# A change to a kernel

A Trainium2 kernel in Tile for eight cores. Each change is traced through the code before it is run; then its result is given, and at the end why.

## The inputs

From the reference program:

~~~python
kernel_name = 'mk_audio_tower_d1_tok_audfeat1024_r4_a91889'
~~~

The reference program's inputs, by name, type and shape, before any split over the cores:

~~~text
x: bfloat16 [64, 125, 256]
L0_tok_h0: bfloat16 [8]
L0_attn_Wq: bfloat16 [256, 256]
L0_attn_bq: bfloat16 [256]
L0_attn_Wk: bfloat16 [256, 256]
L0_attn_bk: bfloat16 [256]
L0_attn_Wv: bfloat16 [256, 256]
L0_attn_bv: bfloat16 [256]
L0_attn_Wo: bfloat16 [256, 256]
L0_attn_bo: bfloat16 [256]
L0_ffn_w_router: bfloat16 [256, 8]
L0_ffn_w1: bfloat16 [8, 256, 1024]
L0_ffn_b1: bfloat16 [8, 1024]
L0_ffn_w2: bfloat16 [8, 1024, 256]
L0_ffn_b2: bfloat16 [8, 256]
~~~

## The kernel

This version passes the check below.

~~~python
import numpy as np
import ml_dtypes
import concourse.bass as bass
import concourse.tile as tile
from concourse import mybir
from concourse.kernels.custom_comms.mesh import tile_mesh_allgather_device
from concourse.libnrt import PhysicalAddress, get_dma_mask_from_physical, logical_to_physical_core_id
BF = mybir.dt.bfloat16
F32 = mybir.dt.float32
U32 = mybir.dt.uint32
ACT = mybir.ActivationFunctionType
ALU = mybir.AluOpType
AX = mybir.AxisListType
GROUPS = [list(range(8))]
NB = 8
T = 125
S1 = 66
S = 36
NT = NB * S
C = 96
NC3 = 3
D = 256
H = 16
E = 8
HID = 1024
CAP = 768
SL = 104
NEG = -3.0e38
def input_shard_spec():
    return {"x": (("core_a", "core_b", "hbm"), None, None)}
def _consts():
    bf = ml_dtypes.bfloat16
    parts = {}
    off = 0
    def put(name, arr):
        nonlocal off
        a = np.zeros((128, arr.shape[1]), np.float32)
        a[: arr.shape[0]] = arr
        parts[name] = (off, arr.shape[1], a)
        off += arr.shape[1]
    put("ident", np.eye(128))
    idg = np.tile(np.concatenate([np.eye(C), np.zeros((C, 1))], 1), (1, NC3 * E)).astype(bf)
    put("lt", (np.arange(C)[:, None] < np.arange(C)[None, :]).astype(np.float32))
    put("iota1", np.tile(np.arange(1, 129)[None, :], (128, 1)))
    eo = np.zeros((128, 64))
    eo[:, 0:16] = 1
    eo[:, 48:64] = 1
    put("eo", eo)
    slopes = np.array([1.0 / ((2.0**8) ** (1.0 / H)) ** (k + 1) for k in range(H)], np.float32)
    hi = slopes.astype(bf).astype(np.float32)
    lo = (slopes - hi).astype(bf).astype(np.float32)
    sl = np.zeros((12, C))
    kp = np.zeros((12, 2, 4, 3, S))
    for c in range(3):
        for hf in range(2):
            r = 2 * (c * 2 + hf)
            heads = hf * 8 + (C * c + np.arange(C)) // S
            sl[r] = hi[heads]
            sl[r + 1] = lo[heads]
            kp[r : r + 2, hf, :, c, :] = np.arange(S)
    kb = np.concatenate([sl, kp.reshape(12, -1)], axis=1).astype(bf)
    cb = np.concatenate([p[2] for p in parts.values()], axis=1).astype(bf)
    offs = {k: (v[0], v[1]) for k, v in parts.items()}
    cf = np.zeros((128, 12), np.float32)
    p = np.arange(128)
    for h in range(8):
        cf[:, h] = 0.25 * (p // 16 == h)
    cf[:, 8] = 1e-5
    pm = np.zeros((8, 8, C), np.float32)
    for q in range(8):
        pm[q, :q, :] = 1.0
    cm = np.zeros((S1, 2 * (S1 + T) + T + S), np.float32)
    rr, ll = np.arange(32) // 8, np.arange(32) % 8
    rsel = (np.arange(S1)[None, :] % 4 == rr[:, None]).astype(np.float32)
    tsel = ((np.arange(T)[None, :] + 6 - 2 * rr[:, None]) % 8 == ll[:, None]).astype(np.float32)
    cm[0:32, 0:S1] = rsel
    cm[0:32, S1 : S1 + T] = tsel
    d = np.arange(T)[None, :] - 2 * np.arange(S1)[:, None] + 6
    band = ((d >= 0) & (d < 8)).astype(np.float32)
    cm[:, S1 + T : S1 + T + T] = band
    cm[:, S1 + T + T : S1 + T + T + S] = band[0:S, 0:S1].T
    return cb, offs, cf, pm, cm.astype(bf), kb, idg
def kernel(tc, ins, outs):
    nc = tc.nc
    cb_np, co, cf_np, pm_np, cm_np, kb_np, idg_np = _consts()
    cb_d = nc.inline_tensor(cb_np, name="cb_const")
    cf_d = nc.inline_tensor(cf_np, name="cf_const")
    pm_d = nc.inline_tensor(pm_np, name="pm_const")
    kb_d = nc.inline_tensor(kb_np, name="kb_const")
    idg_d = nc.inline_tensor(idg_np, name="idg_const")
    cm_d = nc.inline_tensor(cm_np, name="cm_const")
    out_flat = outs[0].rearrange("b s d -> (b s) d")
    import contextlib
    with contextlib.ExitStack() as es:
        cp = es.enter_context(tc.sbuf_pool(name="const", bufs=1))
        wk = es.enter_context(tc.sbuf_pool(name="work", bufs=1))
        rot = es.enter_context(tc.sbuf_pool(name="rot", bufs=3))
        accp = es.enter_context(tc.psum_pool(name="acc", bufs=1))
        psw = es.enter_context(tc.psum_pool(name="psw", bufs=2))
        pss = es.enter_context(tc.psum_pool(name="pss", bufs=4))
        def wps(shape, dt=F32):
            return psw.tile(shape, dt, name="w", tag="w")
        def sps(shape, dt=F32):
            return pss.tile(shape, dt, name="s", tag="s")
        h0c = cp.tile([32, 1], BF, name="h0c")
        h0 = ins["L0_tok_h0"]
        nc.scalar.dma_start(out=h0c[:], in_=h0[:].unsqueeze(0).to_broadcast([4, 8]).unsqueeze(2))
        cm = cp.tile([S1, cm_np.shape[1]], BF, name="cm")
        nc.sync.dma_start(out=cm[:], in_=cm_d[:, :])
        x_sb = cp.tile([T, NB, D], BF, name="x_sb")
        xr = ins["x"].rearrange("b t d -> t b d")
        nc.sync.dma_start(out=x_sb[:, 0:4, :], in_=xr[:, 0:4, :])
        nc.scalar.dma_start(out=x_sb[:, 4:8, :], in_=xr[:, 4:8, :])
        nc.scalar.preload_act_table_set("natural_log_exp_and_others")
        cb = cp.tile([128, cb_np.shape[1]], BF, name="cb")
        nc.sync.dma_start(out=cb[:], in_=cb_d[:, :])
        rows = cp.tile([72, 128], BF, name="rows")
        cf = cp.tile([128, 12], F32, name="cf")
        nc.gpsimd.dma_start(out=cf[:], in_=cf_d[:, :])
        for k, nm in enumerate(["bq", "bk", "bv", "bo"]):
            nc.gpsimd.dma_start(
                out=rows[64 + 2 * k : 66 + 2 * k, :],
                in_=ins["L0_attn_" + nm].rearrange("(c p) -> c p", p=128),
            )
        def K(name):
            o, n = co[name]
            return cb[:, o : o + n]
        ident = K("ident")
        def load_w(name, eng):
            t = cp.tile([128, 2, D], BF, name=name)
            eng.dma_start(out=t[:], in_=ins[name].rearrange("(k p) n -> p k n", p=128))
            return t
        kb = cp.tile([12, kb_np.shape[1]], BF, name="kb")
        nc.gpsimd.dma_start(out=kb[:], in_=kb_d[:, :])
        wq = load_w("L0_attn_Wq", nc.sync)
        wk_ = load_w("L0_attn_Wk", nc.sync)
        nc.sync.dma_start(out=rows[0:64, :], in_=ins["L0_ffn_b1"].rearrange("e (c p) -> (e c) p", p=128))
        wv = load_w("L0_attn_Wv", nc.sync)
        wo = load_w("L0_attn_Wo", nc.sync)
        wr = cp.tile([128, 2, E], BF, name="wr")
        nc.gpsimd.dma_start(out=wr[:], in_=ins["L0_ffn_w_router"].rearrange("(k p) e -> p k e", p=128))
        bo = cp.tile([1, D], BF, name="bo")
        nc.sync.dma_start(out=bo[:], in_=ins["L0_attn_bo"][:].unsqueeze(0))
        b2 = cp.tile([E, D], BF, name="b2")
        nc.sync.dma_start(out=b2[:], in_=ins["L0_ffn_b2"][:, :])
        idg_t = cp.tile([C, NC3, E, C + 1], BF, name="idg")
        nc.sync.dma_start(out=idg_t[:].rearrange("p c e n -> p (c e n)"), in_=idg_d[:, :])
        pid = nc.sync.partition_id()
        pm = cp.tile([8, C], F32, name="pm")
        nc.sync.dma_start(out=pm[:], in_=pm_d[bass.ds(pid, 1), :, :].rearrange("o r c -> (o r) c"))
        w1 = []
        w2 = []
        for e in range(E):
            a = cp.tile([128, 2, HID], BF, name=f"w1_{e}")
            nc.sync.dma_start(out=a[:], in_=ins["L0_ffn_w1"][e].rearrange("(k p) n -> p k n", p=128))
            b = cp.tile([128, 8, D], BF, name=f"w2_{e}")
            nc.sync.dma_start(out=b[:], in_=ins["L0_ffn_w2"][e].rearrange("(k p) n -> p k n", p=128))
            w1.append(a)
            w2.append(b)
        ones = cp.tile([128, 128], BF, name="ones")
        nc.vector.memset(ones[:], 1.0)
        wide = cp.tile([128, 512], BF, name="wide")
        nc.vector.memset(wide[:], 0.0)
        mpad = cp.tile([T, C + S + C], BF, name="mpad")
        nc.vector.memset(mpad[:], 0.0)
        onesd = cp.tile([128, 128], BF, name="onesd")
        nc.vector.memset(onesd[:], 1.0 / D)
        p_sb = cp.tile([C, NB, 3, 2, 64], BF, name="p_sb")
        nc.gpsimd.memset(p_sb[:, :, :, 0, S:64], 0.0)
        v_sb = cp.tile([128, 2, NB, 128], BF, name="v_sb")
        for par in range(2):
            vz = v_sb[:, par, :, :].rearrange("p b (j w) -> p (b j) w", w=32)
            nc.gpsimd.memset(vz[:, :, 16 - 16 * par : 32 - 16 * par], 0.0)
        lg = cp.tile([C, NC3, 16], F32, name="lg")
        nc.gpsimd.memset(lg[:], NEG)
        top2 = cp.tile([C, NC3, 8], F32, name="top2")
        nc.gpsimd.memset(top2[:], NEG)
        hand = contextlib.ExitStack()
        hand.enter_context(tc.manual_schedule(engines={mybir.EngineType.PE, mybir.EngineType.DVE, mybir.EngineType.Activation}))
        def warm(n):
            t = wps([128, 512])
            for _ in range(n):
                nc.tensor.matmul(t[:], ones[:], wide[:], start=True, stop=True, skip_group_check=True)
        warm(6)
        lh = wk.tile([32, S1 + S1], BF, name="lh")
        h0f = wk.tile([32, 1], F32, name="h0f")
        nc.vector.tensor_copy(h0f[:], h0c[:])
        nc.vector.tensor_scalar(lh[:], cm[0:32, 0 : 2 * S1], h0f[:, 0:1], None, ALU.mult)
        nm0 = wk.tile([T, 4], F32, name="nm0")
        nm1 = wk.tile([T, 4], F32, name="nm1")
        nmb = wk.tile([T, NB], BF, name="nmb")
        a_ps = wps([S1, T + S])
        nc.tensor.matmul(a_ps[:, 0:T], lh[:, 0:S1], cm[0:32, S1 : S1 + T], start=True, stop=True, skip_group_check=True)
        nc.tensor.matmul(a_ps[:, T : T + S], lh[:, S1 : 2 * S1], cm[0:32, 0:S], start=False, stop=True, skip_group_check=True)
        a12 = wk.tile([S1, T + S], BF, name="a12")
        nc.vector.tensor_tensor(a12[:], a_ps[:], cm[:, S1 + T : S1 + T + T + S], ALU.mult)
        warm(2)
        mt_ps = wps([T, S])
        nc.tensor.matmul(mt_ps[:], a12[:, 0:T], a12[:, T : T + S], start=True, stop=True)
        nc.vector.tensor_reduce(nm0[:, 0:2], x_sb[:, 0:2, :], axis=AX.X, op=ALU.add)
        nc.vector.tensor_copy(mpad[:, C : C + S], mt_ps[:])
        mt = mpad[:, C : C + S]
        nc.vector.tensor_reduce(nm0[:, 2:4], x_sb[:, 2:4, :], axis=AX.X, op=ALU.add)
        nc.vector.tensor_scalar(nmb[:, 0:4], nm0[:], -1.0 / D, None, ALU.mult)
        for b in range(4, 8):
            junk = rot.tile([T, D], BF, name="junk")
            nc.scalar.activation(junk[:], x_sb[:, b, :], ACT.Copy, scale=-1.0 / D, accum_out=nm1[:, b - 4 : b - 3])
        nc.vector.tensor_copy(nmb[:, 4:8], nm1[:])
        warm(2)
        accA = accp.tile([C, 2, D], F32, name="accA")
        accB = accp.tile([C, 2, D], F32, name="accB")
        def acc(c):
            return accA[:, c, :] if c < 2 else accB[:, 0, :]
        def lgp(c):
            return accB[:, 1, E * c : E * c + E]
        def residual(c):
            first = c != 1
            for b in range(NB):
                o = S * b - C * c
                if o <= -S or o >= C:
                    continue
                nc.tensor.matmul(acc(c), mpad[:, C - o : 2 * C - o], x_sb[:, b, :], start=first, stop=False, skip_group_check=True)
                first = False
        def keep_busy(n):
            for _ in range(n):
                nc.tensor.matmul(accB[:, 1, 32:D], ones[:, 0:C], wide[:, 0 : D - 32], start=False, stop=False, skip_group_check=True)
        HN = NT // 2
        xT = wk.tile([128, 2, NT], BF, name="xT")
        hTb = wk.tile([128, 2, NT], BF, name="hTb")
        hT = [sps([128, 2, 4, S]) for _ in range(2)]
        var_ps = [sps([128, HN]) for _ in range(2)]
        sqs = [rot.tile([128, 2, HN], BF, name="sq") for _ in range(2)]
        def tokens(g):
            for bb in range(4):
                for k in range(2):
                    nc.tensor.matmul(
                        hT[g][:, k, bb, :], x_sb[:, 4 * g + bb, 128 * k : 128 * k + 128], mt,
                        start=(bb + k == 0), stop=False, skip_group_check=True,
                    )
        def centre(g):
            for bb in range(4):
                b = 4 * g + bb
                for k in range(2):
                    nc.tensor.matmul(hT[g][:, k, bb, :], nmb[:, b : b + 1].to_broadcast([T, 128]), mt, start=False, stop=True, skip_group_check=True)
            nc.scalar.activation(sqs[g][:].rearrange("p k s -> p (k s)"), hT[g][:].rearrange("p k b s -> p (k b s)"), ACT.Square)
        def variance(g):
            for k in range(2):
                nc.tensor.matmul(var_ps[g][:], onesd[:], sqs[g][:, k, :], start=(k == 0), stop=(k == 1))
        lnv = [rot.tile([128, HN], F32, name="lnv") for _ in range(2)]
        rstd = [rot.tile([128, HN], F32, name="rstd") for _ in range(2)]
        def normalise(g):
            nc.scalar.activation(rstd[g][:], lnv[g][:], ACT.Exp, scale=-0.5)
            nc.vector.tensor_tensor(
                xT[:, :, HN * g : HN * g + HN],
                hT[g][:].rearrange("p k b s -> p k (b s)"),
                rstd[g][:].unsqueeze(1).to_broadcast([128, 2, HN]),
                ALU.mult,
            )
        tokens(0)
        tokens(1)
        centre(0)
        centre(1)
        variance(0)
        residual(2)
        nc.scalar.activation(lnv[0][:], var_ps[0][:], ACT.Ln, bias=cf[:, 8:9])
        variance(1)
        residual(0)
        residual(1)
        bias_ps = wps([128, 72], BF)
        nc.tensor.transpose(bias_ps[:], rows[:], ident[0:72, 0:72])
        bias = cp.tile([128, 72], F32, name="bias")
        nc.vector.tensor_copy(bias[:], bias_ps[:])
        bvo = cp.tile([128, 4], BF, name="bvo")
        nc.vector.tensor_copy(bvo[:], bias[:, 68:72])
        normalise(0)
        nc.scalar.activation(lnv[1][:], var_ps[1][:], ACT.Ln, bias=cf[:, 8:9])
        normalise(1)
        for g in range(2):
            nc.scalar.activation(hTb[:, :, HN * g : HN * g + HN], hT[g][:].rearrange("p k b s -> p k (b s)"), ACT.Copy)
        wrm = wps([128, 2, E])
        for k in range(2):
            nc.tensor.matmul(wrm[:, 0, :], onesd[:], wr[:, k, :], start=(k == 0), stop=(k == 1))
        wrc = cp.tile([128, 2, E], F32, name="wrc")
        nc.vector.tensor_tensor(wrc[:], wr[:], wrm[:, 0:1, :].to_broadcast([128, 2, E]), ALU.subtract)
        wrs = cp.tile([128, 2, 2, E], BF, name="wrs")
        nc.vector.tensor_copy(wrs[:, 0, :, :], wrc[:])
        nc.vector.tensor_tensor(wrs[:, 1, :, :], wrc[:], wrs[:, 0, :, :], ALU.subtract)
        wot_ps = wps([128, 2, 2, 128], BF)
        for i in range(2):
            for j in range(2):
                nc.tensor.transpose(wot_ps[:, j, i, :], wo[:, i, 128 * j : 128 * j + 128], ident)
        wot = cp.tile([128, 2, D], BF, name="wot")
        nc.scalar.activation(wot[:], wot_ps[:].rearrange("p j i n -> p j (i n)"), ACT.Copy)
        s_ps = []
        def open_scores(i):
            hf = i % 2
            s_ = sps([C, 4, 3, S])
            s_ps.append(s_)
            nc.tensor.matmul(
                s_[:].rearrange("p b c k -> p (b c k)"), kb[:, 0:C], kb[:, C + 432 * hf : C + 432 * hf + 432],
                start=True, stop=False, skip_group_check=True,
            )
        qT = wk.tile([128, 2, NT], BF, name="qT")
        kT = wk.tile([128, 2, NT], BF, name="kT")
        qbd = wk.tile([128, 2, NB, 8, S], BF, name="qbd")
        def project(w, hf):
            p_ = wps([128, NT])
            for k in range(2):
                nc.tensor.matmul(p_[:], w[:, k, 128 * hf : 128 * hf + 128], xT[:, k, :], start=(k == 0), stop=(k == 1))
            return p_
        def spread(h, eng):
            o = qbd[:, :, :, h, :]
            i = qT[:].rearrange("p f (b s) -> p f b s", b=NB)
            if eng is nc.scalar:
                nc.scalar.activation(o, i, ACT.Copy, scale=cf[:, h : h + 1])
            else:
                eng.tensor_scalar(o, i, cf[:, h : h + 1], None, ALU.mult)
        def scores(i):
            g, hf = i // 2, i % 2
            for bb in range(4):
                b = 4 * g + bb
                q2 = qbd[:, hf, b, :, :].rearrange("p h s -> p (h s)")
                for c in range(3):
                    nc.tensor.matmul(
                        s_ps[i][:, bb, c, :], q2[:, C * c : C * c + C], kT[:, hf, S * b : S * b + S],
                        start=False, stop=False, skip_group_check=True,
                    )
            nm = rot.tile([C, 12], BF, name="nmax")
            s3 = s_ps[i][:].rearrange("p b c k -> p (b c) k")
            nc.vector.tensor_reduce(nm[:], s3, axis=AX.X, op=ALU.max, negate=True)
            return nm
        def expo(i, nm):
            g, hf = i // 2, i % 2
            s3 = s_ps[i][:].rearrange("p b c k -> p (b c) k")
            nc.tensor.matmul(s3, ident[0:C, 0:C], nm[:].unsqueeze(2).to_broadcast([C, 12, S]), start=False, stop=True, skip_group_check=True)
            nc.scalar.activation(
                p_sb[:, 4 * g : 4 * g + 4, :, hf, 0:S].rearrange("p b c k -> p (b c) k"), s3, ACT.Exp
            )
        v_ps = []
        def values(g):
            v_ = wps([128, 4, 128])
            v_ps.append(v_)
            for bb in range(4):
                b = 4 * g + bb
                for k in range(2):
                    for hf in range(2):
                        nc.tensor.matmul(
                            v_[64 * hf : 64 * hf + S, bb, :],
                            xT[:, k, S * b : S * b + S],
                            wv[:, k, 128 * hf : 128 * hf + 128],
                            start=(k == 0), stop=(k == 1), skip_group_check=True,
                        )
        def keep_values(g, hf, par, eng):
            r = slice(64 * hf, 64 * hf + S)
            o = v_sb[r, par, 4 * g : 4 * g + 4, :].rearrange("p b (j w) -> p b j w", w=32)[:, :, :, 16 * par : 16 * par + 16]
            i = v_ps[g][r, :, :].rearrange("p b (j w) -> p b j w", w=32)[:, :, :, 16 * par : 16 * par + 16]
            if eng is nc.scalar:
                nc.scalar.activation(o, i, ACT.Copy)
            else:
                nc.vector.tensor_copy(o, i)
        pt_sb = wk.tile([128, NB, 288], BF, name="pt_sb")
        pt_ps = {}
        def turn_p(i):
            pt_ps[i] = sps([128, 2, 288], BF)
            for bb in range(2):
                for c in range(3):
                    src = p_sb[:, 2 * i + bb, c, :, :].rearrange("p h k -> p (h k)")[:, 0 : 64 + S]
                    nc.tensor.transpose(pt_ps[i][0 : 64 + S, bb, C * c : C * c + C], src, ident[0:C, 0:C])
        def keep_p(i, eng):
            o = pt_sb[0 : 64 + S, 2 * i : 2 * i + 2, :]
            if eng is nc.scalar:
                nc.scalar.activation(o, pt_ps[i][0 : 64 + S, :, :], ACT.Copy)
            else:
                nc.vector.tensor_copy(o, pt_ps[i][0 : 64 + S, :, :])
        oeo, _ = co["eo"]
        ctx = wk.tile([128, 2, NB, S], BF, name="ctx")
        xds = {}
        def context(g):
            tiles = xds[g] = []
            for hf in range(2):
                xd = (wps if g == 0 else sps)([128, 2, 4, S])
                tiles.append(xd)
                r = slice(64 * hf, 64 * hf + S)
                for j in range(4):
                    for par in range(2):
                        h = 2 * j + par
                        nc.tensor.matmul(
                            xd[32 * j : 32 * j + 32, 0, :, :],
                            cb[r, oeo + 32 * par : oeo + 32 * par + 32],
                            pt_sb[r, 4 * g : 4 * g + 4, S * h : S * h + S],
                            start=(par == 0), stop=(par == 1), skip_group_check=True,
                        )
            for hf in range(2):
                xd = tiles[hf]
                r = slice(64 * hf, 64 * hf + S)
                for bb in range(4):
                    b = 4 * g + bb
                    for j in range(4):
                        for par in range(2):
                            h = 2 * j + par
                            nc.tensor.matmul(
                                xd[32 * j : 32 * j + 32, 1, bb, :],
                                v_sb[r, par, b, 32 * j : 32 * j + 32],
                                pt_sb[r, b, S * h : S * h + S],
                                start=(par == 0), stop=(par == 1), skip_group_check=True,
                            )
        def keep_context(g):
            for hf in range(2):
                xd = xds[g][hf]
                lden = rot.tile([128, 4, S], F32, name="lden")
                nc.scalar.activation(lden[:], xd[:, 0, :, :], ACT.Ln)
                rden = rot.tile([128, 4, S], F32, name="rden")
                nc.scalar.activation(rden[:], lden[:], ACT.Exp, scale=-1.0)
                nc.vector.tensor_tensor(ctx[:, hf, 4 * g : 4 * g + 4, :], xd[:, 1, :, :], rden[:], ALU.mult)
        p_ = project(wq, 0)
        nc.scalar.activation(qT[:, 0, :], p_[:], ACT.Identity, bias=bias[:, 64:65])
        p_ = project(wq, 1)
        nc.vector.tensor_scalar(qT[:, 1, :], p_[:], bias[:, 65:66], None, ALU.add)
        for h in range(6):
            spread(h, nc.vector)
        spread(7, nc.gpsimd)
        for hf in range(2):
            p_ = project(wk_, hf)
            nc.scalar.activation(kT[:, hf, :], p_[:], ACT.Identity, bias=bias[:, 66 + hf : 67 + hf])
            if hf == 0:
                spread(6, nc.scalar)
        for i in range(4):
            open_scores(i)
        values(0)
        values(1)
        for g in range(2):
            for hf in range(2):
                for par in range(2):
                    if g + hf + par < 3:
                        keep_values(g, hf, par, nc.scalar)
        wow_ps = wps([128, 2, E])
        for i in range(2):
            for j in range(2):
                for v in range(2):
                    nc.tensor.matmul(wow_ps[:, i, :], wot[:, j, 128 * i : 128 * i + 128], wrs[:, v, j, :], start=(j == 0 and v == 0), stop=(j == 1 and v == 1), skip_group_check=True)
        wow = cp.tile([128, 2, E], BF, name="wow")
        nc.vector.tensor_copy(wow[:], wow_ps[:])
        lb_ps = wps([C, E])
        n = 0
        for k in range(2):
            for l, r in ((0, wow[:, k, :]), (2, wrs[:, 0, k, :]), (2, wrs[:, 1, k, :])):
                nc.tensor.matmul(lb_ps[:], bvo[:, l + k : l + k + 1].to_broadcast([128, C]), r, start=(n == 0), stop=(n == 5))
                n += 1
        lb = cp.tile([C, E], F32, name="lb")
        nc.vector.tensor_copy(lb[:], lb_ps[:])
        for c in range(NC3):
            for k in range(2):
                nc.tensor.matmul(lgp(c), hTb[:, k, C * c : C * c + C], wr[:, k, :], start=False, stop=False, skip_group_check=True)
        def output_bias(c):
            nc.tensor.matmul(acc(c), ones[0:1, 0:C], bo[:], start=False, stop=False, skip_group_check=True)
            for k in range(2):
                nc.tensor.matmul(acc(c), bvo[:, k : k + 1].to_broadcast([128, C]), wo[:, k, :], start=False, stop=False, skip_group_check=True)
        n0 = scores(0)
        n1 = scores(1)
        n2 = scores(2)
        expo(0, n0)
        n3 = scores(3)
        expo(1, n1)
        keep_values(1, 1, 1, nc.vector)
        output_bias(0)
        expo(2, n2)
        turn_p(0)
        turn_p(1)
        keep_p(0, nc.vector)
        expo(3, n3)
        keep_p(1, nc.vector)
        output_bias(1)
        context(0)
        turn_p(2)
        turn_p(3)
        keep_p(2, nc.vector)
        keep_p(3, nc.vector)
        output_bias(2)
        context(1)
        ctxf = ctx[:].rearrange("p h b s -> p h (b s)")
        xn = wk.tile([C, NC3, D], BF, name="xn")
        nmr = wk.tile([C, NC3], F32, name="nmr")
        stats = wk.tile([C, NC3, 6], F32, name="stats")
        mv = wk.tile([C, NC3, 2], F32, name="mv")
        ln2 = wk.tile([C, NC3], F32, name="ln2")
        rs2 = wk.tile([C, NC3], F32, name="rs2")
        mx = wk.tile([C, NC3, 8], F32, name="mx")
        rep = wk.tile([C, NC3, 16], F32, name="rep")
        selb = wk.tile([C, NC3, E], BF, name="selb")
        q1 = wk.tile([C, NC3, E], F32, name="q1")
        q1b = wk.tile([C, NC3, E], BF, name="q1b")
        olt, _ = co["lt"]
        lt = cb[0:C, olt : olt + C]
        oio, _ = co["iota1"]
        iota1 = cb[0:C, oio : oio + SL]
        pk = wk.tile([C, NC3, E, SL], BF, name="pk")
        def out_proj(c):
            for k in range(2):
                nc.tensor.matmul(acc(c), ctxf[:, k, C * c : C * c + C], wo[:, k, :], start=False, stop=(k == 1), skip_group_check=True)
        def route():
            nc.vector.tensor_tensor(
                lg[:, :, 0:E], accB[:, 1, 0 : NC3 * E].rearrange("p (c e) -> p c e", c=NC3),
                lb[:].unsqueeze(1).to_broadcast([C, NC3, E]), ALU.add,
            )
            for c in range(NC3):
                nc.vector.max(mx[:, c, :], lg[:, c, 0:E])
            stat(2)
            nc.vector.tensor_copy(top2[:, :, 0:2], mx[:, :, 0:2])
            for c in range(NC3):
                nc.vector.match_replace(rep[:, c, :], top2[:, c, :], lg[:, c, :], 3.0e38)
            nc.vector.tensor_scalar(selb[:], rep[:, :, 0:E], 1.0e38, None, ALU.is_gt)
            stat(1)
        def logits_attn(c):
            for k in range(2):
                nc.tensor.matmul(lgp(c), ctxf[:, k, C * c : C * c + C], wow[:, k, :], start=False, stop=False, skip_group_check=True)
        def stat(c):
            nc.vector.bn_stats(stats[:, c, :], acc(c))
            nc.vector.bn_aggr(mv[:, c, :], stats[:, c, :])
        def scale2(lo, hi):
            nc.scalar.activation(ln2[:, lo:hi], mv[:, lo:hi, 1], ACT.Ln, bias=cf[0:C, 8:9])
            nc.scalar.activation(rs2[:, lo:hi], ln2[:, lo:hi], ACT.Exp, scale=-0.5)
        def norm2(lo, hi):
            nc.vector.scalar_tensor_tensor(nmr[:, lo:hi], mv[:, lo:hi, 0], -1.0, rs2[:, lo:hi], ALU.mult, ALU.mult)
            for c in range(lo, hi):
                nc.scalar.activation(xn[:, c, :], acc(c), ACT.Identity, bias=nmr[:, c : c + 1], scale=rs2[:, c : c + 1])
        def place():
            pos = wps([C, NC3, E])
            n = 0
            for c in range(NC3):
                for m in range(c + 1):
                    nc.tensor.matmul(pos[:, c, :], lt if m == c else ones[0:C, 0:C], selb[:, m, :], start=(n == 0), stop=(n == 5), skip_group_check=True)
                    n += 1
            nc.vector.scalar_tensor_tensor(q1[:], pos[:], 1.0, selb[:], ALU.add, ALU.mult)
        def one_hot(dst, q, c, eng, lo, hi):
            if eng is nc.gpsimd:
                for e in range(lo, hi):
                    eng.tensor_scalar(dst[:, c, e, :], iota1, q[:, c, e : e + 1], None, ALU.is_equal)
                return
            eng.tensor_tensor(
                dst[:, c, lo:hi, :],
                iota1.unsqueeze(1).to_broadcast([C, hi - lo, SL]),
                q[:, c, lo:hi].unsqueeze(2).to_broadcast([C, hi - lo, SL]),
                ALU.is_equal,
            )
        keep_context(0)
        out_proj(0)
        stat(0)
        keep_context(1)
        scale2(0, 1)
        for c in range(NC3):
            logits_attn(c)
        out_proj(2)
        out_proj(1)
        idle = sps([128, 512])
        def rest_busy(n):
            for _ in range(n):
                nc.tensor.matmul(idle[:], ones[:], wide[:], start=True, stop=True, skip_group_check=True)
        rest_busy(4)
        route()
        scale2(1, 3)
        place()
        cnt_ps = wps([1, E])
        for c in range(NC3):
            nc.tensor.matmul(cnt_ps[:], ones[0:C, 0:1], selb[:, c, :], start=(c == 0), stop=(c == 2))
        rest_busy(3)
        cnt = wk.tile([1, E], F32, name="cnt")
        nc.vector.tensor_copy(cnt[:], cnt_ps[:])
        norm2(0, 1)
        norm2(1, 3)
        for c in range(NC3):
            one_hot(pk, q1, c, nc.vector, 0, 2)
        for c in range(NC3):
            one_hot(pk, q1, c, nc.gpsimd, 6, 8)
        for c in range(NC3):
            one_hot(pk, q1, c, nc.vector, 2, 5)
        cmx = wk.tile([1, 1], mybir.dt.int32, name="cmx")
        nc.vector.tensor_reduce(cmx[:], cnt[:], axis=AX.X, op=ALU.max)
        cnts = wk.tile([8, E], F32, name="cnts")
        tile_mesh_allgather_device(tc, cnts[:], cnt[:], "R p f -> S (R p) f", replica_groups=GROUPS)
        idg = idg_t[:]
        gkb = idg[:, :, :, C]
        gate = wk.tile([C, NC3, E], F32, name="gate")
        def gates():
            ex = wk.tile([C, NC3, E], F32, name="ex")
            nmx = wk.tile([C, NC3], F32, name="nmx")
            nc.vector.scalar_tensor_tensor(nmx[:], mx[:, :, 0], -1.0, rs2[:], ALU.mult, ALU.mult)
            for c in range(NC3):
                nc.scalar.activation(ex[:, c, :], lg[:, c, 0:E], ACT.Exp, bias=nmx[:, c : c + 1], scale=rs2[:, c : c + 1])
            nc.vector.tensor_tensor(ex[:], ex[:], selb[:], ALU.mult)
            gs = wk.tile([C, NC3], F32, name="gs")
            nc.vector.tensor_reduce(gs[:], ex[:], axis=AX.X, op=ALU.add)
            nc.vector.reciprocal(gs[:], gs[:])
            nc.vector.tensor_tensor(gate[:], ex[:], gs[:].unsqueeze(2).to_broadcast([C, NC3, E]), ALU.mult)
        def capacity():
            pre_ps = wps([C, E])
            nc.tensor.matmul(pre_ps[:], pm[:], cnts[:], start=True, stop=True)
            gpos = wk.tile([C, NC3, E], F32, name="gpos")
            nc.vector.tensor_tensor(gpos[:], q1[:], pre_ps[:].unsqueeze(1).to_broadcast([C, NC3, E]), ALU.add)
            nc.vector.scalar_tensor_tensor(gkb, gpos[:], float(CAP) + 0.5, gate[:], ALU.is_lt, ALU.mult)
        def gate_bias():
            gT_ps = wps([E, NT], BF)
            for c in range(NC3):
                nc.tensor.transpose(gT_ps[:, C * c : C * c + C], gkb[:, c, :], ident[0:C, 0:C])
            gT = wk.tile([E, NT], BF, name="gT")
            nc.vector.tensor_copy(gT[:], gT_ps[:])
            for c in range(NC3):
                nc.tensor.matmul(acc(c), gT[:, C * c : C * c + C], b2[:], start=False, stop=False, skip_group_check=True)
        def expert_pass(pk, experts, groups, last=None):
            n = len(experts)
            xgs = []
            st = {}
            def gather(lo, hi):
                xg = rot.tile([128, 2, hi - lo, SL], BF, name="xg")
                for e in range(lo, hi):
                    xgs.append(xg[:, :, e - lo, :])
                for k in range(2):
                    xg_ps = sps([128, (hi - lo) * SL])
                    for c in range(NC3):
                        nc.tensor.matmul(
                            xg_ps[:], xn[:, c, 128 * k : 128 * k + 128], pk[:, c, lo:hi, :].rearrange("p e s -> p (e s)"),
                            start=(c == 0), stop=(c == 2),
                        )
                    dst = xg[:, k, :, :].rearrange("p e s -> p (e s)")
                    if k == 0:
                        nc.scalar.activation(dst, xg_ps[:], ACT.Copy)
                    else:
                        nc.vector.tensor_copy(dst, xg_ps[:])
            def up(e):
                hid = rot.tile([128, 8, SL], BF, name="hid")
                for half in range(2):
                    h_ps = sps([128, 4, SL])
                    for cc in range(4):
                        ch = 4 * half + cc
                        for k in range(2):
                            nc.tensor.matmul(
                                h_ps[:, cc, :], experts[e][0][:, k, 128 * ch : 128 * ch + 128], xgs[e][:, k, :],
                                start=(k == 0), stop=(k == 1),
                            )
                    for cc in range(4):
                        ch = 4 * half + cc
                        bcol = experts[e][2][:, ch : ch + 1]
                        if cc % 2 == 0:
                            nc.scalar.activation(hid[:, ch, :], h_ps[:, cc, :], ACT.Relu, bias=bcol)
                        else:
                            nc.vector.tensor_scalar(hid[:, ch, :], h_ps[:, cc, :], bcol, 0.0, ALU.add, ALU.max)
                st[e] = [hid]
            def turn(e):
                pt_ps = wps([SL, NC3, C + 1])
                for c in range(NC3):
                    nc.tensor.matmul(pt_ps[:, c, :], pk[:, c, e, :], experts[e][3][:, c, :], start=True, stop=True, skip_group_check=True)
                pkT = rot.tile([SL, NC3, C], BF, name="pkT")
                nc.vector.tensor_copy(pkT[:], pt_ps[:, :, 0:C])
                gcol = rot.tile([SL, 1], F32, name="gcol")
                nc.vector.tensor_reduce(gcol[:], pt_ps[:, :, C], axis=AX.X, op=ALU.add)
                st[e] += [pkT, gcol]
            def down(e):
                hid, _, gcol = st[e]
                o_ps = wps([SL, D])
                for ch in range(8):
                    nc.tensor.matmul(o_ps[:], hid[:, ch, :], experts[e][1][:, ch, :], start=(ch == 0), stop=(ch == 7), skip_group_check=True)
                o_sb = rot.tile([SL, D], BF, name="o_sb")
                nc.scalar.activation(o_sb[:], o_ps[:], ACT.Copy, scale=gcol[:, 0:1])
                st[e].append(o_sb)
            def combine(e):
                _, pkT, _, o_sb = st[e]
                for c in range(NC3):
                    nc.tensor.matmul(acc(c), pkT[:, c, :], o_sb[:], start=False, stop=False, skip_group_check=True)
            gather(*groups[0])
            up(0)
            if n > 1:
                gather(*groups[1])
                gates()
                up(1)
                capacity()
            turn(0)
            for e in range(1, n + 1):
                down(e - 1)
                if e < n:
                    turn(e)
                if e == 1:
                    if n > 1:
                        gate_bias()
                if e == 1 and n > 1:
                    for c in range(NC3):
                        one_hot(pk, q1, c, nc.vector, 5, 6)
                if e == 2 and n > 2:
                    gather(*groups[2])
                if e + 1 < n:
                    up(e + 1)
                if e == n and last is not None:
                    last()
                combine(e - 1)
        def overflow():
            over = nc.values_load(cmx[0:1, 0:1], min_val=0, max_val=NT)
            with tc.If(over > SL):
                gko = wk.tile([C, NC3, E], BF, name="gko")
                nc.vector.tensor_copy(gko[:], gkb)
                with tc.For_i(0, E, 1) as ie:
                    w1o = wk.tile([128, 2, HID], BF, name="w1o")
                    nc.sync.dma_start(out=w1o[:], in_=ins["L0_ffn_w1"][bass.ds(ie, 1), :, :].rearrange("o (k p) n -> p (o k) n", p=128))
                    w2o = wk.tile([128, 8, D], BF, name="w2o")
                    nc.sync.dma_start(out=w2o[:], in_=ins["L0_ffn_w2"][bass.ds(ie, 1), :, :].rearrange("o (k p) n -> p (o k) n", p=128))
                    qo = wk.tile([C, NC3, 1], F32, name="qo")
                    nc.vector.tensor_copy(qo[:], q1[:, :, bass.ds(ie, 1)])
                    nc.vector.tensor_copy(gkb[:, :, 0:1], gko[:, :, bass.ds(ie, 1)])
                    bo_ = wk.tile([128, 8], F32, name="bo_")
                    nc.vector.tensor_copy(bo_[:], bias[:, bass.ds(ie * 8, 8)])
                    pko = wk.tile([C, NC3, 1, SL], BF, name="pko")
                    for _ in range(2):
                        nc.vector.tensor_scalar(qo[:], qo[:], -float(SL), None, ALU.add)
                        for c in range(NC3):
                            one_hot(pko, qo, c, nc.vector, 0, 1)
                        expert_pass(pko, [(w1o, w2o, bo_, idg[:, :, 0, :])], [(0, 1)])
        every_expert = [(w1[e], w2[e], bias[:, 8 * e : 8 * e + 8], idg[:, :, e, :]) for e in range(E)]
        expert_pass(pk, every_expert, [(0, 2), (2, 5), (5, 8)], overflow)
        y = wk.tile([C, NC3, D], BF, name="y")
        every = wk.tile([C, NC3, 8, D], BF, name="every")
        out_c = out_flat.rearrange("(r c p) d -> c p r d", r=8, c=NC3)
        def route_to_zero(arm):
            rank = arm.logical % 8
            phys = [logical_to_physical_core_id(arm.logical - rank + r, arm.node_id_4 & 1, trn_type="TRN2") for r in range(8)]
            masks = [get_dma_mask_from_physical(phys[r], phys[0]) for r in range(8)]
            return rank, PhysicalAddress.from_phys(phys[0], node_id=arm.node_id_4), masks
        for c in range(NC3):
            if c == 1:
                nc.vector.tensor_copy(y[:, c, :], acc(c))
            else:
                nc.scalar.activation(y[:, c, :], acc(c), ACT.Copy)
        hand.close()
        with tc.collective(replica_groups=GROUPS, shared_outs=[every[:]], sems=NC3) as cc:
            for arm in tc.SwitchCoreId([mybir.EngineType.Pool, mybir.EngineType.SP], n=256):
                rank, pa, masks = route_to_zero(arm)
                if rank:
                    for c in range(NC3):
                        cc.remote_dma(
                            every[:, c, rank, :], y[:, c, :], remote_sem=cc.sems[c],
                            pid=pa.pnc, routing_id=pa.rid, dma_engine_mask=masks[rank],
                        )
                else:
                    cc.wait_entry_barrier(synchronizes=[every[:]])
                    nc.sync.dma_start(out=out_flat[0:NT, :].rearrange("(c p) d -> p c d", p=C), in_=y[:])
                    total = sum(bin(m).count("1") for m in masks[1:])
                    for c in range(NC3):
                        cc.wait_inc(cc.sems[c], total, acquire=[every[:, c, 1:8, :]])
                        nc.sync.dma_start(out=out_c[c][:, 1:8, :], in_=every[:, c, 1:8, :])
~~~

## The check

Each version is built for the chip and then run in the instruction-level simulator with its race detector on. The run must end, and the outputs must be finite and agree with the reference within bounds. A version can fail by a data race, a semaphore race, a deadlock, NaN or inf, wrong values, a read of memory that it has not written, or a refusal by the build. The simulator fills memory that was never written with NaN and refuses most reads of bytes that still belong to an earlier tile. Tile gives a tile its slot at its first write; tiles of one tag take their slots in the order in which the code first writes them, while other ready work may be reordered; a deadlock over slots is found when the kernel is built. The race detector takes semaphore waits and drains, with what follows from them, as order. Queue order serves between TensorE's matmuls and transposes, except in the row-tile case below; on another engine it does not order a compute instruction's write after an earlier compute instruction's read, whatever the distance. It also counts as data races, when nothing orders them, two engines on one PSUM bank and 32-partition quadrant, reads included; two matmuls from different row tiles of one tiling mode into one bank and quadrant; and two Pool instructions in which different Q7 cores both read or both write the same 16 partitions, the cores being counted from each operand's start partition. A wait on an engine's compute instruction covers its earlier compute instructions. Most reads of SBUF or PSUM bytes last written under another tensor's name are refused, padding included.

## Change 1, to the kernel above

~~~diff
--- before.py
+++ after.py
@@ -210,20 +210,17 @@
         accA = accp.tile([C, 2, D], F32, name="accA")
         accB = accp.tile([C, 2, D], F32, name="accB")
         def acc(c):
-            return accA[:, c, :] if c < 2 else accB[:, 0, :]
+            return accA[:, c - 1, :] if c else accB[:, 0, :]
         def lgp(c):
             return accB[:, 1, E * c : E * c + E]
         def residual(c):
-            first = c != 1
+            first = c != 2
             for b in range(NB):
                 o = S * b - C * c
                 if o <= -S or o >= C:
                     continue
                 nc.tensor.matmul(acc(c), mpad[:, C - o : 2 * C - o], x_sb[:, b, :], start=first, stop=False, skip_group_check=True)
                 first = False
-        def keep_busy(n):
-            for _ in range(n):
-                nc.tensor.matmul(accB[:, 1, 32:D], ones[:, 0:C], wide[:, 0 : D - 32], start=False, stop=False, skip_group_check=True)
         HN = NT // 2
         xT = wk.tile([128, 2, NT], BF, name="xT")
         hTb = wk.tile([128, 2, NT], BF, name="hTb")
@@ -260,44 +257,29 @@
         tokens(1)
         centre(0)
         centre(1)
+        warm(1)
         variance(0)
-        residual(2)
+        residual(0)
         nc.scalar.activation(lnv[0][:], var_ps[0][:], ACT.Ln, bias=cf[:, 8:9])
         variance(1)
-        residual(0)
         residual(1)
+        residual(2)
         bias_ps = wps([128, 72], BF)
         nc.tensor.transpose(bias_ps[:], rows[:], ident[0:72, 0:72])
+        normalise(0)
+        nc.scalar.activation(lnv[1][:], var_ps[1][:], ACT.Ln, bias=cf[:, 8:9])
+        normalise(1)
         bias = cp.tile([128, 72], F32, name="bias")
         nc.vector.tensor_copy(bias[:], bias_ps[:])
         bvo = cp.tile([128, 4], BF, name="bvo")
         nc.vector.tensor_copy(bvo[:], bias[:, 68:72])
-        normalise(0)
-        nc.scalar.activation(lnv[1][:], var_ps[1][:], ACT.Ln, bias=cf[:, 8:9])
-        normalise(1)
+        warm(2)
         for g in range(2):
             nc.scalar.activation(hTb[:, :, HN * g : HN * g + HN], hT[g][:].rearrange("p k b s -> p k (b s)"), ACT.Copy)
-        wrm = wps([128, 2, E])
-        for k in range(2):
-            nc.tensor.matmul(wrm[:, 0, :], onesd[:], wr[:, k, :], start=(k == 0), stop=(k == 1))
-        wrc = cp.tile([128, 2, E], F32, name="wrc")
-        nc.vector.tensor_tensor(wrc[:], wr[:], wrm[:, 0:1, :].to_broadcast([128, 2, E]), ALU.subtract)
-        wrs = cp.tile([128, 2, 2, E], BF, name="wrs")
-        nc.vector.tensor_copy(wrs[:, 0, :, :], wrc[:])
-        nc.vector.tensor_tensor(wrs[:, 1, :, :], wrc[:], wrs[:, 0, :, :], ALU.subtract)
-        wot_ps = wps([128, 2, 2, 128], BF)
-        for i in range(2):
-            for j in range(2):
-                nc.tensor.transpose(wot_ps[:, j, i, :], wo[:, i, 128 * j : 128 * j + 128], ident)
-        wot = cp.tile([128, 2, D], BF, name="wot")
-        nc.scalar.activation(wot[:], wot_ps[:].rearrange("p j i n -> p j (i n)"), ACT.Copy)
         s_ps = []
         def open_scores(i):
-            hf = i % 2
-            s_ = sps([C, 4, 3, S])
-            s_ps.append(s_)
             nc.tensor.matmul(
-                s_[:].rearrange("p b c k -> p (b c k)"), kb[:, 0:C], kb[:, C + 432 * hf : C + 432 * hf + 432],
+                s_ps[i][:].rearrange("p b c k -> p (b c k)"), kb[:, 0:C], kb[:, C + 432 * (i % 2) : C + 432 * (i % 2) + 432],
                 start=True, stop=False, skip_group_check=True,
             )
         qT = wk.tile([128, 2, NT], BF, name="qT")
@@ -412,6 +394,18 @@
                 rden = rot.tile([128, 4, S], F32, name="rden")
                 nc.scalar.activation(rden[:], lden[:], ACT.Exp, scale=-1.0)
                 nc.vector.tensor_tensor(ctx[:, hf, 4 * g : 4 * g + 4, :], xd[:, 1, :, :], rden[:], ALU.mult)
+        wrm = wps([128, 2, E])
+        for k in range(2):
+            nc.tensor.matmul(wrm[:, 0, :], onesd[:], wr[:, k, :], start=(k == 0), stop=(k == 1))
+        wrc = cp.tile([128, 2, E], F32, name="wrc")
+        nc.vector.tensor_tensor(wrc[:], wr[:], wrm[:, 0:1, :].to_broadcast([128, 2, E]), ALU.subtract)
+        wrs = cp.tile([128, 2, 2, E], BF, name="wrs")
+        nc.vector.tensor_copy(wrs[:, 0, :, :], wrc[:])
+        nc.vector.tensor_tensor(wrs[:, 1, :, :], wrc[:], wrs[:, 0, :, :], ALU.subtract)
+        for i in range(4):
+            s_ps.append(sps([C, 4, 3, S]))
+        open_scores(2)
+        open_scores(3)
         p_ = project(wq, 0)
         nc.scalar.activation(qT[:, 0, :], p_[:], ACT.Identity, bias=bias[:, 64:65])
         p_ = project(wq, 1)
@@ -419,20 +413,35 @@
         for h in range(6):
             spread(h, nc.vector)
         spread(7, nc.gpsimd)
+        open_scores(0)
         for hf in range(2):
             p_ = project(wk_, hf)
             nc.scalar.activation(kT[:, hf, :], p_[:], ACT.Identity, bias=bias[:, 66 + hf : 67 + hf])
             if hf == 0:
                 spread(6, nc.scalar)
-        for i in range(4):
-            open_scores(i)
+        open_scores(1)
+        def output_bias(c):
+            nc.tensor.matmul(acc(c), ones[0:1, 0:C], bo[:], start=False, stop=False, skip_group_check=True)
+            for k in range(2):
+                nc.tensor.matmul(acc(c), bvo[:, k : k + 1].to_broadcast([128, C]), wo[:, k, :], start=False, stop=False, skip_group_check=True)
+        wot_ps = wps([128, 2, 2, 128], BF)
+        for i in range(2):
+            for j in range(2):
+                nc.tensor.transpose(wot_ps[:, j, i, :], wo[:, i, 128 * j : 128 * j + 128], ident)
+        wot = cp.tile([128, 2, D], BF, name="wot")
+        nc.scalar.activation(wot[:], wot_ps[:].rearrange("p j i n -> p j (i n)"), ACT.Copy)
         values(0)
-        values(1)
-        for g in range(2):
-            for hf in range(2):
-                for par in range(2):
-                    if g + hf + par < 3:
-                        keep_values(g, hf, par, nc.scalar)
+        output_bias(0)
+        output_bias(1)
+        for hf in range(2):
+            for par in range(2):
+                keep_values(0, hf, par, nc.scalar)
+        n0 = scores(0)
+        n1 = scores(1)
+        n2 = scores(2)
+        expo(0, n0)
+        n3 = scores(3)
+        expo(1, n1)
         wow_ps = wps([128, 2, E])
         for i in range(2):
             for j in range(2):
@@ -440,6 +449,10 @@
                     nc.tensor.matmul(wow_ps[:, i, :], wot[:, j, 128 * i : 128 * i + 128], wrs[:, v, j, :], start=(j == 0 and v == 0), stop=(j == 1 and v == 1), skip_group_check=True)
         wow = cp.tile([128, 2, E], BF, name="wow")
         nc.vector.tensor_copy(wow[:], wow_ps[:])
+        values(1)
+        for hf in range(2):
+            for par in range(2):
+                keep_values(1, hf, par, nc.scalar if hf else nc.vector)
         lb_ps = wps([C, E])
         n = 0
         for k in range(2):
@@ -451,25 +464,12 @@
         for c in range(NC3):
             for k in range(2):
                 nc.tensor.matmul(lgp(c), hTb[:, k, C * c : C * c + C], wr[:, k, :], start=False, stop=False, skip_group_check=True)
-        def output_bias(c):
-            nc.tensor.matmul(acc(c), ones[0:1, 0:C], bo[:], start=False, stop=False, skip_group_check=True)
-            for k in range(2):
-                nc.tensor.matmul(acc(c), bvo[:, k : k + 1].to_broadcast([128, C]), wo[:, k, :], start=False, stop=False, skip_group_check=True)
-        n0 = scores(0)
-        n1 = scores(1)
-        n2 = scores(2)
-        expo(0, n0)
-        n3 = scores(3)
-        expo(1, n1)
-        keep_values(1, 1, 1, nc.vector)
-        output_bias(0)
         expo(2, n2)
         turn_p(0)
         turn_p(1)
         keep_p(0, nc.vector)
         expo(3, n3)
         keep_p(1, nc.vector)
-        output_bias(1)
         context(0)
         turn_p(2)
         turn_p(3)
@@ -504,12 +504,12 @@
             )
             for c in range(NC3):
                 nc.vector.max(mx[:, c, :], lg[:, c, 0:E])
-            stat(2)
+            stat(1)
             nc.vector.tensor_copy(top2[:, :, 0:2], mx[:, :, 0:2])
             for c in range(NC3):
                 nc.vector.match_replace(rep[:, c, :], top2[:, c, :], lg[:, c, :], 3.0e38)
             nc.vector.tensor_scalar(selb[:], rep[:, :, 0:E], 1.0e38, None, ALU.is_gt)
-            stat(1)
+            stat(2)
         def logits_attn(c):
             for k in range(2):
                 nc.tensor.matmul(lgp(c), ctxf[:, k, C * c : C * c + C], wow[:, k, :], start=False, stop=False, skip_group_check=True)
@@ -547,10 +547,11 @@
         stat(0)
         keep_context(1)
         scale2(0, 1)
+        norm2(0, 1)
         for c in range(NC3):
             logits_attn(c)
+        out_proj(1)
         out_proj(2)
-        out_proj(1)
         idle = sps([128, 512])
         def rest_busy(n):
             for _ in range(n):
@@ -565,14 +566,11 @@
         rest_busy(3)
         cnt = wk.tile([1, E], F32, name="cnt")
         nc.vector.tensor_copy(cnt[:], cnt_ps[:])
-        norm2(0, 1)
         norm2(1, 3)
         for c in range(NC3):
             one_hot(pk, q1, c, nc.vector, 0, 2)
         for c in range(NC3):
-            one_hot(pk, q1, c, nc.gpsimd, 6, 8)
-        for c in range(NC3):
-            one_hot(pk, q1, c, nc.vector, 2, 5)
+            one_hot(pk, q1, c, nc.gpsimd, 4, 8)
         cmx = wk.tile([1, 1], mybir.dt.int32, name="cmx")
         nc.vector.tensor_reduce(cmx[:], cnt[:], axis=AX.X, op=ALU.max)
         cnts = wk.tile([8, E], F32, name="cnts")
@@ -666,11 +664,14 @@
                 for c in range(NC3):
                     nc.tensor.matmul(acc(c), pkT[:, c, :], o_sb[:], start=False, stop=False, skip_group_check=True)
             gather(*groups[0])
+            if n > 1:
+                for c in range(NC3):
+                    one_hot(pk, q1, c, nc.vector, 2, 4)
             up(0)
             if n > 1:
-                gather(*groups[1])
                 gates()
                 up(1)
+                gather(*groups[1])
                 capacity()
             turn(0)
             for e in range(1, n + 1):
@@ -680,9 +681,6 @@
                 if e == 1:
                     if n > 1:
                         gate_bias()
-                if e == 1 and n > 1:
-                    for c in range(NC3):
-                        one_hot(pk, q1, c, nc.vector, 5, 6)
                 if e == 2 and n > 2:
                     gather(*groups[2])
                 if e + 1 < n:
@@ -712,7 +710,7 @@
                             one_hot(pko, qo, c, nc.vector, 0, 1)
                         expert_pass(pko, [(w1o, w2o, bo_, idg[:, :, 0, :])], [(0, 1)])
         every_expert = [(w1[e], w2[e], bias[:, 8 * e : 8 * e + 8], idg[:, :, e, :]) for e in range(E)]
-        expert_pass(pk, every_expert, [(0, 2), (2, 5), (5, 8)], overflow)
+        expert_pass(pk, every_expert, [(0, 2), (2, 4), (4, 8)], overflow)
         y = wk.tile([C, NC3, D], BF, name="y")
         every = wk.tile([C, NC3, 8, D], BF, name="every")
         out_c = out_flat.rearrange("(r c p) d -> c p r d", r=8, c=NC3)
~~~

### Trace

1. The diff, hunk by hunk.
- `acc` is remapped: acc(0)=accB[:,0], acc(1)=accA[:,0], acc(2)=accA[:,1]. `residual` takes `first = c != 2`. `keep_busy` goes.
- `warm(1)` is added before `variance(0)` (tag "w"). The residual order becomes 0, 1, 2. The bias copies move behind both `normalise` calls, and `warm(2)` is added.
- The `wrm`/`wrc`/`wrs` and `wot` blocks move later. `open_scores` now writes tiles made beforehand (tag "s"), in the order 2, 3, 0, 1.
- `output_bias(0)` and `(1)`, the `values` and `keep_values` calls and the `scores` calls are reordered. `values(1)` comes after `wow`.
- In `route`, `stat(1)` and `stat(2)` swap.
- `norm2(0, 1)` comes before `logits_attn`, and `out_proj(1)` before `out_proj(2)`.
- One-hots: DVE 0–2, Pool 4–8, DVE 2–4 inside `expert_pass`. Groups become (0,2), (2,4), (4,8).

2. Accumulator flags. Does every region start clean? Residual(0) has start=True on accB[:,0]. By the Trainium skill's PSUM page this clears the bits of the whole 2 KiB bank over the written quadrants, here 0–2 for 96 rows, so the `lgp` columns are clear too. Residual(1) starts accA. Residual(2) has first=False on every trip, comes after residual(1), and finds clear bits in columns 256–511, so its first matmul overwrites. For c=2, offsets 36b−192 lie in (−36, 96) for b=5 (−12), 6 (24) and 7 (60), each matmul writing all 96 rows. The new mapping and the new flag agree. The first `lgp` matmul, `hTb` against `wr`, overwrites clear columns and later ones add.

3. Is anything added to acc twice or lost? `output_bias(0)` and `(1)` follow `values(0)`; `output_bias(2)` stays before `context(1)`. Each runs once, after residuals and before `out_proj`. `bvo` is written by DVE before `wrc`, ahead of these reads. `keep_busy` has no call in the printed code.

4. Tag "w", two slots. The order of first writes is warm(6), a_ps, warm(2), mt_ps, warm(2), warm(1), bias_ps, warm(2), wrm, wq0, wq1, wk0, wk1, wot_ps, v0, wow_ps, v1, lb_ps, xd, xd. Does any tile need a release lying behind itself on the PE?
- warm(1) can take the slot of mt_ps, read by the `mpad` copy: early.
- wrm can take the slot of bias_ps, released by the DVE `bias` copy after `normalise(1)`; that needs only variance(1) and the centring, both earlier on PE.
- wq1 needs wrm, read by `wrc`. wk0 needs wq0 (ACT `qT[:,0]`), wk1 needs wq1 (DVE `qT[:,1]`). wot_ps needs the ACT `kT` copy of half 0, v0 that of half 1.
- wow_ps needs the `wot` copy, which on ACT precedes the first keep_values.
- v1 needs the four ACT copies of v0, placed before the exponentials.
- lb_ps needs the DVE `wow` copy. The first xd needs both engines' keep_values(1), traced before `lb`. The second needs the `lb` copy.
Every release depends on PE work already issued, so no cycle forms here.

5. Tag "s", four slots. hT0, hT1, var0 and var1 hold them, then s2, s3, s0, s1, then pt0 and onward. Opening s2 and s3 needs the var tiles (read by Ln) or hT tiles (last read by the ACT `hTb` copies, already issued). s0 and s1 take the others; ACT does not depend on later PE work.

6. The sharper question in that tag: turn_p(1) comes before `expo(3, n3)`. If slots went strictly round in opening order, pt0 would take s2's slot and pt1 s3's, and s3 is freed only by the exponential whose matmul is behind turn_p(1) on the PE: a cycle. Tile, however, allocates from a free pool. When turn_p(0) and turn_p(1) are reached, s0 and s1 have had their last access, the exponentials of expo(0) and expo(1), both traced earlier, so two slots are free or become free without expo(3). pt2 and pt3 come after expo(2) and expo(3). The cycle therefore does not follow, though this step rests on slots not being bound to a fixed rotation.

7. Rotating SBUF tags. "nmax" has three buffers: n3 needs n0, whose reader is the matmul in `expo(0, n0)`, issued before scores(3). "xg" has three buffers and three gathers; the largest grows from 2·3·104·2=1248 to 2·4·104·2=1664 bytes, +1248 in all. An overflow pass writes a fourth and more, after every `up` has run on PE.

8. Values. keep_values covers (0,hf,par) with four ACT copies and (1,hf,par) with two DVE and two ACT copies: all eight once. DVE reads v1 rows 0–35 while ACT reads rows 64–99: quadrants 0–1 against 2–3, which the PSUM page gives as clean. The engine-zeroed halves of `v_sb` are untouched.

9. norm2(0,1) early. `mv[:,0]` comes from stat(0) after out_proj(0). `rs2[:,0:1]` comes from scale2(0,1). ACT then reads accB[:,0] while logits_attn writes accB[:,1], the same bank. The ACT read is traced first and Tile tracks overlap by bank within a tensor, so PE waits; ACT waits only on DVE's `nmr`, which waits on neither. acc(0) is complete by then. norm2(1,3) fills the rest of `xn` before the first gather.

10. stat order. stat(1) and stat(2) both read accA, after both out_proj calls in the trace, and scale2(1,3) comes after both. At the end, `y` takes acc(1) on DVE and acc(2) on ACT, both in accA; same-bank accesses of two engines within one tensor are serialized.

11. One-hot coverage. Experts 0–1, 4–7 and 2–3 are each written once. gather(2,4) follows its DVE writes. gather(4,8) at e=2 follows the Pool writes through tracked dependences. `up(2)` at e=1 has xgs[2], `up(3)` at e=2 has xgs[3], `up(4)` at e=3 has xgs[4]; `up(7)` at e=6 has xgs[7]. Indices append in order 0–7. The last gather's PSUM output is 4·104=416 fp32, 1664 bytes, within one bank. With n=1 in overflow the new block is skipped. Pool's compute operands are SBUF, and all its compute instructions start at partition 0, so each core keeps its own rows.

12. Moved names. `wrs` is written before `wow_ps` reads it, `wot` before it also; `wow` before `lb` and logits_attn. `hTb` and `wr` are ready before the `lgp` matmuls. `s_ps[i]` exists before each open_scores, and each opening precedes its scores call.

13. Weighing. Flags, coverage and data order close. The riskiest new access is the first write of pt1 in turn_p(1) under the changed opening order; it is closed by the exponentials of expo(0) and expo(1) freeing two slots ahead of it in a free pool. Expected: the version passes, with a remaining chance of a slot deadlock at build.

Verdict before the run: it passes the check (chance of passing: 82 in 100).

### Result

The version passed the check.

## Why change 1 passed

A near version deadlocked:

~~~text
concourse.bass_interp.DeadlockException: Deadlock detected!
Tile w_613 (needed by I-614, InstMatmult from kernel.py::471) is waiting for a slot of tag 'w' (without tag= or offset=, a tile's tag is its name) of pool 'psw' (bufs=2); all of that tag's slots are held by w_515, w_524.
If the tiles on a line above must be live at the same time, raise bufs= for their tag or give some of them another tag.
Core 0, ins I-615, InstMatmult from kernel.py::471 deadlocked waiting for instruction I-614, InstMatmult from kernel.py::471 to start in instruction I-615
[cut]
~~~

From that version to this one (the hunks that bear on the fault; 3 others are left out):

~~~diff
--- before.py
+++ after.py
@@ -460,9 +450,8 @@
         wow = cp.tile([128, 2, E], BF, name="wow")
         nc.vector.tensor_copy(wow[:], wow_ps[:])
-        context(0)
-        turn_p(2)
-        turn_p(3)
-        keep_p(2, nc.vector)
-        keep_p(3, nc.vector)
+        values(1)
+        for hf in range(2):
+            for par in range(2):
+                keep_values(1, hf, par, nc.scalar if hf else nc.vector)
         lb_ps = wps([C, E])
         n = 0
@@ -476,4 +465,15 @@
             for k in range(2):
                 nc.tensor.matmul(lgp(c), hTb[:, k, C * c : C * c + C], wr[:, k, :], start=False, stop=False, skip_group_check=True)
+        expo(2, n2)
+        turn_p(0)
+        turn_p(1)
+        keep_p(0, nc.vector)
+        expo(3, n3)
+        keep_p(1, nc.vector)
+        context(0)
+        turn_p(2)
+        turn_p(3)
+        keep_p(2, nc.vector)
+        keep_p(3, nc.vector)
         output_bias(2)
         context(1)
~~~

It could most easily have broken at tag "w", where two slots serve the whole chain of PSUM tiles. The near version wrote `context(0)`, which takes two "w" tiles through `wps if g == 0 else sps`, before `lb_ps = wps([C, E])`.

In the near version the message has w_613 waiting at `kernel.py::471` with w_515 and w_524 holding both slots. Counting from the hunk header, 471 is the `lb_ps` matmul; the holders are the two `xd` tiles of `context(0)`: tiles and instructions share one count (w_613, then I-614), and from w_515 to w_524 there is room for exactly the eight matmuls that `context(0)` writes into its first tile before it makes the second. They are freed in `keep_context(0)`, whose DVE multiply into `ctx` stands behind `nc.vector.tensor_copy(lb[:], lb_ps[:])` in the hand-kept DVE order. That copy waits for the `lb_ps` matmul, and the matmul waits for a slot, so the wait closes on itself.

In the passing version `context(0)` stands after `lb_ps` and its copy. The first `xd` needs `values(1)` released by `keep_values`, the second needs the `lb` copy, and both are traced earlier. The next "w" tile, `pos` in `place()`, follows `keep_context(0)`.

The rule is that a tile of a full tag waits for a release, and on a hand-ordered engine the release must not stand behind the waiter or behind work that needs the waiter's result, as the `lb` copy does here. It comes from the message and from the order in the code. A deadlock found at build produces no program.

On a chip. No chip run of this version is shown, and a pass in the simulator leaves that open.

The trace in hindsight. Step 4 decided it: its list puts `lb_ps` before both `xd` tiles and gives the second `xd` the `lb` copy as its release. That is the order which the near version reversed. The step stops at the `xd` tiles and does not follow the next "w" tile, `pos`; its release by `keep_context(0)` is traced earlier.

Step 13 names the first write of pt1 in tag "s" as the riskiest access, while the near version failed in tag "w". Step 6 rests on Tile's free pool rather than a fixed rotation; the pass settles that this order builds. Recounted and correct: offsets −12, 24 and 60; 1248 to 1664 bytes; `up(7)` at e=6.

To carry over. When blocks that take tiles of a two-slot PSUM tag are reordered under a hand-kept schedule, list the tag's tiles in first-write order and check that the instruction freeing each slot does not stand behind work that waits for that slot.
